# A change to a kernel

A Trainium2 kernel in raw Bass. Each change is traced through the code before it is run; then its result is given, and at the end why.

## The inputs

The reference program's inputs, by name, type and shape:

~~~text
x: float32 [16, 128, 256]
ctx_2048: float32 [16, 128, 256]
L0_attn_weight: float32 [2, 256]
L0_attn_bias: float32 [256]
L0_attn_decay_value: float32 [2, 1]
L0_xattn_decay: float32 [1, 16, 1]
L0_ffn_ln1_w: float32 [256]
L0_ffn_ln2_w: float32 [256]
L0_ffn_wq: float32 [256, 2048]
L0_ffn_wk: float32 [256, 2048]
L0_ffn_wv: float32 [256, 2048]
L0_ffn_wo: float32 [2048, 256]
L0_ffn_gate_w: float32 [16, 256]
L0_ffn_eg_w: float32 [16, 176, 256]
L0_ffn_eu_w: float32 [16, 176, 256]
L0_ffn_ed_w: float32 [16, 256, 176]
L0_ffn_sg_w: float32 [352, 256]
L0_ffn_su_w: float32 [352, 256]
L0_ffn_sd_w: float32 [256, 352]
~~~

## The kernel

This version passes the check below. Parts that the changes do not touch are left out, as marked.

~~~python
from contextlib import ExitStack
import concourse.bass as bass
from concourse import mybir
F32 = mybir.dt.float32
F32R = mybir.dt.float32r
ALU = mybir.AluOpType
ACT = mybir.ActivationFunctionType
P = 128
B, S, D = 16, 128, 256
NT = B * S // P
G = 4
TG = NT // G
N = TG * P
KD = D // P
H, HD = 16, 128
PAIRS = H // 2
STEPS = 2 * G
# ... lines 18 to 23 stand in the diff
WSPLIT = WT - P
SELP = 64
LN_EPS = 1e-5
RMS_EPS = 1e-6
# ... lines 28 to 30 left out
assert NT == B and H % 2 == 0 and CT == JB * BODIES and KD == 2
PRODUCTS = ((0, 0), (0, 1), (1, 0))
def decoder_layer(nc, x, xT, ctxT, bands, ident_in, mask_in, aw, bias, decay, columns, w_att, gateT, w_moe, out):
    with ExitStack() as ctx:
        def sb(name, shape, dt=F32, at=ctx):
            return at.enter_context(nc.sbuf_tensor(name, shape, dt))
        def sem(name):
            return ctx.enter_context(nc.semaphore(name))
        bank = [ctx.enter_context(nc.psum_tensor(f"bank{n}", [P, N], F32)) for n in range(8)]
        xs = sb("xs", [P, NT, D])
        x2 = sb("x2", [P, NT, D])
        xn = sb("xn", [P, NT, D])
        hT = [sb("hT_hi", [P, KD, NT * P], F32R), sb("hT_lo", [P, KD, NT * P], F32R)]
# ... lines 44 to 47 left out
        stats = sb("stats", [P, NT, 6])
        mv = sb("mv", [P, NT, 2])
        var = sb("var", [P, G, 2 * TG])
        std = sb("std", [P, G, 2 * TG])
# ... lines 52 to 57 stand in the diff
        w_qk = [sb("w_qk_hi", [P, 2, 2, KD, HD], F32R), sb("w_qk_lo", [P, 2, 2, KD, HD], F32R)]
        w_v = [sb("w_v_hi", [P, KD, 2 * HD], F32R), sb("w_v_lo", [P, KD, 2 * HD], F32R)]
        w_o = [sb("w_o_hi", [P, 2, D], F32R), sb("w_o_lo", [P, 2, D], F32R)]
        raw_m = sb("raw_m", [P, JB, WT])
        with ExitStack() as first:
            xT_sb = sb("xT_sb", [P, KD, NT * P], at=first)
            ctx_sb = sb("ctx_sb", [P, KD, NT * P], at=first)
            run_sb = sb("run_sb", [P, KD, NT * P], at=first)
            band = sb("band", [P, KD, D], at=first)
            pow0 = sb("pow0", [P, KD, D], at=first)
            pow1 = sb("pow1", [P, KD, D], at=first)
            wsum = sb("wsum", [P, KD, D], at=first)
            w1_row = sb("w1_row", [P, D], at=first)
            bias_row = sb("bias_row", [P, D], at=first)
            dv = sb("dv", [P, 2], at=first)
        with ExitStack() as second:
            v_sb = sb("v_sb", [P, NT, 2 * HD], at=second)
            qT = sb("qT", [P, N], at=second)
            kT = sb("kT", [P, N], at=second)
            pT = sb("pT", [P, N], at=second)
            oT = [sb("oT_hi", [P, G + 1, N], F32R, second), sb("oT_lo", [P, G + 1, N], F32R, second)]
            prob = sb("prob", [P, TG, S], at=second)
            rowmax = sb("rowmax", [P, TG], at=second)
# ... lines 81 to 107 stand in the diff
        ld_xT, ld_x, ld_ctx = (sems(*(f"{n}{g}" for g in range(G))) for n in ("ld_xT", "ld_x", "ld_ctx"))
        ld_qk = sems("ld_qk0", "ld_qk1")
        stored = sem("stored")
        dve_chain, ctx_sq, w_ready, x_bias, xw_done, x_added, run_ready, run_T, x_scanned = sems(
# ... lines 112 to 114 left out
        xn_ready, xn_T, h_hi, h_lo = sems("xn_ready", "xn_T", "h_hi", "h_lo")
        q_done, k_done, s_done, pt_done, o_done, v_done, wo_done = sems(
            "q_done", "k_done", "s_done", "pt_done", "o_done", "v_done", "wo_done")
        q_sbuf, k_sbuf, pt_sbuf, v_sbuf, o_hi, o_lo = sems("q_sbuf", "k_sbuf", "pt_sbuf", "v_sbuf", "o_hi", "o_lo")
        masked, nbias_ready, exp_done, rinv_ready, prob_ready, wo_added = sems(
# ... lines 120 to 122 left out
        squared, gate_split, zeroed, logit_done, centred, lexp_done, cw_ready, cw_T, cwT_ready, x_outer = sems(
            "squared", "gate_split", "zeroed", "logit_done", "centred", "lexp_done", "cw_ready", "cw_T", "cwT_ready", "x_outer")
        wm_hi_ready, wm_ready, g_done, u_done, c_done, d_done = sems(
            "wm_hi_ready", "wm_ready", "g_done", "u_done", "c_done", "d_done")
        silu_ready, gated_ready, hid_ready, hh_hi, hh_lo, acc_added, final_ready = sems(
            "silu_ready", "gated_ready", "hid_ready", "hh_hi", "hh_lo", "acc_added", "final_ready")
        def group_of(n):
            return slice(n * N, (n + 1) * N)
        def cols(n, w=P):
            return slice(n * w, (n + 1) * w)
# ... lines 133 to 141 left out
        LAST = PAIRS * STEPS
# ... lines 143 to 150 left out
        def _(sp):
            def load_group(dst, src, signal, g):
                sp.dma_start(dst[:, :, group_of(g)], src.rearrange("(c p) t -> p c t", p=P)[:, :, group_of(g)]).then_inc(signal[g], 16)
            load_group(ctx_sb, ctxT, ld_ctx, 0)
            load_group(xT_sb, xT, ld_xT, 0)
            sp.dma_start(band[:], bands).then_inc(ld_small, 16)
            sp.dma_start(w1_row[:], row_bcast(aw[1], D)).then_inc(ld_small, 16)
            sp.dma_start(dv[:], row_bcast(decay, 2)).then_inc(ld_small, 16)
            sp.dma_start(vec[:], columns).then_inc(ld_small, 16)
            sp.dma_start(bias_row[:], row_bcast(bias, D)).then_inc(ld_small, 16)
            sp.dma_start(ident[:], ident_in).then_inc(ld_small, 16)
            sp.dma_start(mask[:], mask_in).then_inc(ld_small, 16)
            for g in range(G):
                sp.dma_start(xs[:, tiles(g), :], x.rearrange("t p d -> p t d")[:, tiles(g), :]).then_inc(ld_x[g], 16)
# ... lines 165 to 167 left out
            def load_qk(pair, head):
                sp.dma_start(raw_qk[:, head], w_att[pair, :, cols(head, 2 * KD * HD)].rearrange(
                    "p (a c n) -> p a c n", a=2, c=KD)).then_inc(ld_qk[head], 16)
            def load_v(pair):
                sp.dma_start(raw_v[:], w_att[pair, :, cols(2, 2 * KD * HD)].rearrange(
                    "p (c n) -> p c n", c=KD)).then_inc(ld_v, 16)
            def load_o(pair):
                sp.dma_start(raw_o[:], w_att[pair, :, cols(3, 2 * D)].rearrange(
                    "p (a n) -> p a n", a=2)).then_inc(ld_o, 16)
            load_qk(0, 0)
            load_v(0)
# ... lines 179 to 185 stand in the diff
                load_v(i + 1)
                sp.wait_ge(qk_ready[1], i + 1)
# ... lines 188 to 196 stand in the diff
                sp.wait_ge(final_ready, TG * (g + 1))
                sp.dma_start(out.rearrange("t p d -> p t d")[:, tiles(g), :], xn[:, tiles(g), :]).then_inc(stored, 16)
            sp.wait_ge(stored, 16 * G)
        @block.tensor
        def _(pe):
            def split_matmul(out_ap, pairs, first=True, last=True, **kw):
                n, total = 0, len(pairs) * len(PRODUCTS)
                for stat, mov in pairs:
                    for a, b in PRODUCTS:
                        mm = nc.tensor.matmul(out_ap, stat(a), mov(b), start=first and n == 0,
                                              stop=last and n == total - 1, **kw)
                        n += 1
                return mm
            def attend_decay(g):
                pe.wait_ge(ld_xT[g], 16)
                for t in range(TG * g, TG * (g + 1)):
                    for c in range(KD):
                        mm = nc.tensor.matmul(bank[t // 2][:, cols(t % 2, D)], xT_sb[:, c, cols(t)], wsum[:, c, :],
                                              start=c == 0, stop=c == KD - 1)
                    if t % 2:
                        mm.then_inc(xw_done, 1)
            def turn_sums(g):
                pe.wait_ge(run_ready, g + 1)
                for t in range(TG * g, TG * (g + 1)):
                    if t % 2 == 0:
                        pe.wait_ge(x_added, t // 2 + 1)
                    for c in range(KD):
                        mm = nc.tensor.transpose(bank[t // 2][:, D * (t % 2) + P * c:D * (t % 2) + P * (c + 1)],
                                                 run_sb[:, c, cols(t)], ident[:])
                    if t % 2:
                        mm.then_inc(run_T, 1)
            def turn_normed(g, c, ps):
                for b in range(TG):
                    mm = nc.tensor.transpose(ps[:, cols(b)], xn[:, TG * g + b, cols(c)], ident[:])
                mm.then_inc(xn_T, 1)
# ... lines 232 to 243 left out
            def project(j, which, ps, chunks=range(KD)):
                head, g = j // G, j % G
                for c in chunks:
                    mm = split_matmul(ps[:], [(lambda a: w_qk[a][:, head, which, c, :],
                                               lambda b: hT[b][:, c, group_of(g)])], first=c == 0, last=c == KD - 1)
                return mm
            def weighted_values(n, j):
                head, g = j // G, j % G
                pe.wait_ge(pt_sbuf, n + 1)
                for b in range(TG):
                    mm = nc.tensor.matmul(O_PS[:, cols(b)], v_sb[:, TG * g + b, cols(head)], pT[:, cols(b)],
                                          start=True, stop=True)
                mm.then_inc(o_done, 1)
            def transpose_probs(n):
                pe.wait_ge(prob_ready, n + 1)
                for b in range(TG):
                    mm = nc.tensor.transpose(PT_PS[:, cols(b)], prob[:, b, :], ident[:])
                mm.then_inc(pt_done, 1)
            def values(i, g, first):
                for half in range(2):
                    if g:
                        pe.wait_ge(v_sbuf, 2 * G * i + 2 * (g - 1) + half + 1)
                    elif not first:
                        pe.wait_ge(wo_added, 2 * G * i - 2 + half + 1)
                    for b in range(2):
                        t = TG * g + 2 * half + b
                        mm = split_matmul(VO_PS[half][:, cols(b, D)],
                                          [(lambda a, c=c: hT[a][:, c, cols(t)], lambda m, c=c: w_v[m][:, c, :])
                                           for c in range(KD)])
                    mm.then_inc(v_done, 1)
            def project_out(pair, g):
                pe.wait_ge(o_lo, STEPS * pair + G + g + 1)
                for half in range(2):
                    if g:
                        pe.wait_ge(wo_added, 2 * G * pair + 2 * (g - 1) + half + 1)
                    else:
                        pe.wait_ge(v_sbuf, 2 * G * pair + 2 * (G - 1) + half + 1)
                    for b in range(2):
                        t = 2 * half + b
                        mm = split_matmul(VO_PS[half][:, cols(b, D)],
                                          [(lambda a, h=h: oT[a][:, G if h else g, cols(t)], lambda w, h=h: w_o[w][:, h, :])
                                           for h in range(2)])
                    mm.then_inc(wo_done, 1)
            def attention_step(i, j, first):
# ... lines 288 to 290 left out
                if first and j < G:
                    pe.wait_ge(h_lo, KD * (j + 1))
# ... lines 293 to 299 left out
                project(j, 0, Q_PS, [1]).then_inc(q_done, 1)
                if not first or j >= 1:
                    pe.wait_ge(k_sbuf, n)
                project(j, 1, K_PS).then_inc(k_done, 1)
# ... lines 304 to 309 left out
                if j >= 6:
                    if j == 6:
                        pe.wait_ge(o_ready, i + 1)
                    project_out(i, j - 6)
# ... lines 314 to 317 left out
                for b in range(TG):
                    mm = nc.tensor.matmul(S_PS[:, cols(b)], qT[:, cols(b)], kT[:, cols(b)], start=True, stop=True)
                mm.then_inc(s_done, 1)
            for g in range(G):
                turn_input(g)
# ... lines 323 to 364 stand in the diff
                    for b in range(2):
# ... lines 366 to 417 stand in the diff
            copy, square = ACT.Copy, ACT.Square
            def square_context(g):
                act.wait_ge(ld_ctx[g], 16)
                nc.scalar.activation(ctx_sb[:, :, group_of(g)], ctx_sb[:, :, group_of(g)], square).then_inc(ctx_sq, 1)
# ... lines 422 to 424 left out
            def affine(dst, g, at, ready, count, done):
                act.wait_ge(ready, count)
                for b in range(TG):
                    ins = nc.scalar.activation(dst[:, TG * g + b, :], xs[:, TG * g + b, :], ACT.Identity,
                                               bias=shift[:, g, at + b:at + b + 1], scale=rstd[:, g, at + b:at + b + 1])
                    ins.then_inc(done, 1)
            def high(norm, g, c, ps):
                act.wait_ge(xn_T, norm * G * KD + KD * g + c + 1)
                nc.scalar.activation(hT[0][:, c, group_of(g)], ps[:], copy, scale=lnw[:, norm, c:c + 1]).then_inc(h_hi, 1)
            def weights_high(loaded, value, raw, parts):
                act.wait_ge(loaded, value)
                nc.scalar.activation(parts[0], raw, copy).then_inc(w_hi_ready, 1)
# ... lines 437 to 453 left out
            def exponentials(n):
                act.wait_ge(nbias_ready, n + 1)
                for b in range(TG):
# ... lines 457 to 463 stand in the diff
                act.wait_ge(q_done, n + 1)
                nc.scalar.activation(qT[:], Q_PS[:], copy).then_inc(q_sbuf, 1)
                if j == 0:
                    if not first:
                        act.wait_ge(k_done, n)
                    weights_high(ld_qk[1], 16 * i + 16, *qk_parts(1))
                if j == 2:
# ... lines 471 to 480 stand in the diff
                        act.wait_ge(v_done, 2 * G * i + 2 * (j - 1) + half + 1)
# ... lines 482 to 491 stand in the diff
                    t = TG * g + b
                    ins = nc.scalar.activation(xn[:, t, :], xs[:, t, :], square, accum_out=mv[:, t, 0:1])
                ins.then_inc(squared, 1)
            def stream_root(g):
                square_root(2 * G + g + 1, g, TG)
            def exponentials_of_logits(g):
                act.wait_ge(centred, g + 1)
                nc.scalar.activation(logit[:, tiles(g), :], logit[:, tiles(g), :], ACT.Exp).then_inc(lexp_done, 1)
            def weight_rows(g):
                act.wait_ge(cw_T, g + 1)
# ... lines 502 to 526 stand in the diff
                if not first or s >= 2:
                    act.wait_ge(gated_ready, n - 1)
# ... lines 529 to 539 stand in the diff
                square_root(3 * G + g + 1, g, TG)
# ... lines 541 to 564 stand in the diff
        @block.gpsimd
        def _(pool):
            def weights_low(value, raw, parts, ready):
                pool.wait_ge(w_hi_ready, value)
                nc.gpsimd.tensor_tensor(parts[1], raw, parts[0].bitcast(F32), ALU.subtract).then_inc(ready, 1)
# ... lines 570 to 577 left out
            def second_layernorm(g):
                pool.wait_ge(ln2_ready, g + 1)
                for b in range(TG):
                    t = TG * g + b
                    nc.gpsimd.tensor_scalar(x2[:, t, :], xs[:, t, :], mv[:, t, 0:1], rstd[:, g, b:b + 1],
                                            ALU.subtract, ALU.mult).then_inc(x2_ready, 1)
# ... lines 584 to 590 left out
            weights_low(2, *v_parts(), v_ready)
            second_layernorm(0)
            def normalise(n):
# ... lines 594 to 600 stand in the diff
                if j == 0:
# ... lines 602 to 636 stand in the diff
        @block.vector
        def _(dve):
            chain = [0]
# ... lines 640 to 677 left out
            def shifts(g, at, done):
                nc.vector.scalar_tensor_tensor(shift[:, g, at:at + TG], mv[:, tiles(g), 0], -1.0,
                                               rstd[:, g, at:at + TG], ALU.mult, ALU.mult).then_inc(done, 1)
# ... lines 681 to 706 left out
            def low(norm, g, c, ps):
                dve.wait_ge(h_hi, norm * G * KD + KD * g + c + 1)
                nc.vector.scalar_tensor_tensor(hT[1][:, c, group_of(g)], ps[:], lnw[:, norm, c:c + 1],
                                               hT[0][:, c, group_of(g)].bitcast(F32), ALU.mult, ALU.subtract).then_inc(h_lo, 1)
# ... lines 711 to 736 left out
            def split_outputs(n, j):
# ... lines 738 to 741 left out
                nc.vector.tensor_tensor(oT[1][:, slot, :], O_PS[:], oT[0][:, slot, :].bitcast(F32),
                                        ALU.subtract).then_inc(o_lo, 1)
# ... lines 744 to 746 left out
            def add_outputs(pair, g, first=False):
                for half in range(2):
                    if first:
                        dve.wait_ge(x_copied, 2 * g + half + 1)
                    dve.wait_ge(wo_done, 2 * G * pair + 2 * g + half + 1)
                    nc.vector.tensor_tensor(xs[:, tiles(g, half), :], pair_of(VO_PS[half]), xs[:, tiles(g, half), :],
                                            ALU.add).then_inc(wo_added, 1)
            def attention_step(i, j, first):
                n = STEPS * i + j
                if not first or j >= 2:
                    copy_probs(n - 2)
                if not first or j >= 1:
                    row_bias(n - 1)
                if not first or j >= 2:
                    split_outputs(n - 2, (j - 2) % STEPS)
                if not first or j >= 1:
                    inverse_sum(n - 1)
                dve.wait_ge(k_done, n + 1)
                nc.vector.tensor_copy(kT[:], K_PS[:]).then_inc(k_sbuf, 1)
                if j < 2 and not first:
                    add_outputs(i - 1, j + 2)
                if j >= 6:
                    add_outputs(i, j - 6, first)
# ... lines 770 to 790 stand in the diff
                ts = tiles(g)
                dve.wait_ge(lexp_done, g + 1)
                link(nc.vector.tensor_reduce(lsum[:, ts], logit[:, ts, :], mybir.AxisListType.X, ALU.add))
                link(nc.vector.reciprocal(lsum[:, ts], lsum[:, ts]))
                link(nc.vector.tensor_tensor(logit[:, ts, :], logit[:, ts, :], per_tile(lsum[:, ts]), ALU.mult))
                for t in range(TG * g, TG * (g + 1)):
                    ins = nc.vector.max(best[:, t, :], logit[:, t, :])
                link(ins)
                link(nc.vector.memset(best[:, ts, TOPK:8], -1.0))
                for t in range(TG * g, TG * (g + 1)):
                    ins = nc.vector.match_replace(rest[:, t, :], best[:, t, :], logit[:, t, :], 0.0)
                link(ins)
                link(nc.vector.tensor_tensor(cw[:, ts, :], logit[:, ts, :], rest[:, ts, :], ALU.subtract))
                link(nc.vector.tensor_reduce(csum[:, ts], cw[:, ts, :], mybir.AxisListType.X, ALU.add))
                link(nc.vector.reciprocal(csum[:, ts], csum[:, ts]))
                link(nc.vector.tensor_tensor(cw[:, ts, :], cw[:, ts, :], per_tile(csum[:, ts]), ALU.mult))
                link(nc.vector.tensor_copy(cw_hi[:, ts, :], cw[:, ts, :]))
                dve.wait_ge(zeroed, 1)
                nc.vector.tensor_copy(cw_rows[:, ts, 0:E], cw_hi[:, ts, :].bitcast(F32))
# ... lines 810 to 834 stand in the diff
                dve.wait_ge(d_done, count)
                for half in range(2):
                    ins = nc.vector.tensor_tensor(xs[:, tiles(g, half), :], pair_of(ACC_PS[half]), xs[:, tiles(g, half), :], ALU.add)
                ins.then_inc(acc_added, 1)
            def expert_step(i, s, first):
                g, j, par = s // JB, s % JB, s % 2
                n = MSTEPS * i + s
                dve.wait_ge(silu_ready, n + 1)
                dve.wait_ge(u_done, n + 1)
                nc.vector.tensor_tensor(gated[:, par, :], U_PS[par][:], silu[:, par, :], ALU.mult).then_inc(gated_ready, 1)
                dve.wait_ge(gated_ready, n + 1)
                dve.wait_ge(c_done, n + 1)
                nc.vector.tensor_tensor(hid[:, par, :], CW_PS[:], gated[:, par, :], ALU.mult).then_inc(hid_ready, 1)
                if j == 0 and (not first or g >= 1):
                    add_group(n, (g - 1) % G, 2 * g if first else None)
                dve.wait_ge(hh_hi, n + 1)
                nc.vector.tensor_tensor(hh[1][:, par, :], hid[:, par, :], hh[0][:, par, :].bitcast(F32),
                                        ALU.subtract).then_inc(hh_lo, 1)
            def last_moments(g):
                dve.wait_ge(acc_added, G * (BODIES - 1) + g + 1)
                moments(g)
                nc.vector.tensor_scalar(var[:, g, 0:TG], mv[:, tiles(g), 1], LN_EPS, None, ALU.add).then_inc(var_ready, 1)
            def last_layernorm(g):
                invert(g, TG, 3 * G + g + 1)
                for b in range(TG):
                    t = TG * g + b
                    nc.vector.tensor_scalar(xn[:, t, :], xs[:, t, :], mv[:, t, 0:1], rstd[:, g, b:b + 1],
                                            ALU.subtract, ALU.mult).then_inc(final_ready, 1)
# ... lines 863 to 879 stand in the diff
                    expert_step(i, s, False)
            for s in range(MSTEPS):
                expert_step(BODIES - 1, s, False)
                if s >= JB and s % JB == 1:
                    last_moments(s // JB - 1)
                if s >= JB and s % JB == 3:
                    last_layernorm(s // JB - 1)
# ... lines 887 to 891 left out
def kernel(**inputs):
# ... lines 893 to 922 left out
    low = expert < E
# ... lines 924 to 946 left out
~~~

## The check

Each version is built for the chip and then run in the instruction-level simulator with its race detector on. The run must end, and the outputs must be finite and agree with the reference within bounds. A version can fail by a data race, a semaphore race, a deadlock, NaN or inf, wrong values, a read of memory that it has not written, or a refusal by the build. The simulator fills memory that was never written with NaN and refuses most reads of bytes that still belong to an earlier tile.

## Change 1, to the kernel above

~~~diff
--- before.py
+++ after.py
@@ -18,6 +18,7 @@
 E, TOPK, I, SI = 16, 6, 176, 352
 CT = -(-(E * I + SI) // P)
 JB = 5
+JB_EARLY = 3
 BODIES = CT // JB
 MSTEPS = G * JB
 WT = 2 * KD * P + D + P
@@ -52,6 +53,8 @@
         rstd = sb("rstd", [P, G, 2 * TG])
         shift = sb("shift", [P, G, 2 * TG])
         pause = sb("pause", [P, 1])
+        gate_raw = sb("gate_raw", [P, KD, E])
+        gate_w = [sb("gate_hi", [P, KD, E], F32R), sb("gate_lo", [P, KD, E], F32R)]
         raw_qk = sb("raw_qk", [P, 2, 2, KD, HD])
         raw_v = sb("raw_v", [P, KD, 2 * HD])
         raw_o = sb("raw_o", [P, 2, D])
@@ -81,27 +84,27 @@
             nbias = sb("nbias", [P, TG], at=second)
             rowsum = sb("rowsum", [P, TG], at=second)
             rinv = sb("rinv", [P, TG], at=second)
+            early = second.enter_context(ExitStack())
+            wm = [[sb(f"wm_{part}{j}", [P, w], F32R, early) for j in range(JB_EARLY)] for part, w in (("hi", WT), ("lo", WSPLIT))]
+            logit = sb("logit", [P, NT, E], at=early)
+            lmax = sb("lmax", [P, NT], at=early)
+            lsum = sb("lsum", [P, NT], at=early)
+            csum = sb("csum", [P, NT], at=early)
+            best = sb("best", [P, NT, 8], at=early)
+            rest = sb("rest", [P, NT, E], at=early)
+            cw = sb("cw", [P, NT, E], at=early)
+            cw_hi = sb("cw_hi", [P, NT, E], F32R, early)
+            cw_rows = sb("cw_rows", [P, NT, SELP], at=early)
+            cwT = sb("cwT", [SELP, NT * P], F32R, early)
         with ExitStack() as third:
-            wm = [sb("wm_hi", [P, JB, WT], F32R, third), sb("wm_lo", [P, JB, WSPLIT], F32R, third)]
-            gate_raw = sb("gate_raw", [P, KD, E], at=third)
-            gate_w = [sb("gate_hi", [P, KD, E], F32R, third), sb("gate_lo", [P, KD, E], F32R, third)]
-            logit = sb("logit", [P, NT, E], at=third)
-            lmax = sb("lmax", [P, NT], at=third)
-            lsum = sb("lsum", [P, NT], at=third)
-            csum = sb("csum", [P, NT], at=third)
-            best = sb("best", [P, NT, 8], at=third)
-            rest = sb("rest", [P, NT, E], at=third)
-            cw = sb("cw", [P, NT, E], at=third)
-            cw_hi = sb("cw_hi", [P, NT, E], F32R, third)
-            cw_rows = sb("cw_rows", [P, NT, SELP], at=third)
-            cwT = sb("cwT", [SELP, NT * P], F32R, third)
+            for part, w in enumerate((WT, WSPLIT)):
+                wm[part] += [sb(f"wm_{('hi', 'lo')[part]}{j}", [P, w], F32R, third) for j in range(JB_EARLY, JB)]
             silu = sb("silu", [P, 2, N], at=third)
             gated = sb("gated", [P, 2, N], at=third)
             hid = sb("hid", [P, 2, N], at=third)
             hh = [sb("hh_hi", [P, 2, N], F32R, third), sb("hh_lo", [P, 2, N], F32R, third)]
         Q_PS, K_PS, VO_PS, S_PS, PT_PS, O_PS = bank[0], bank[1], bank[2:4], bank[4], bank[5], bank[6]
-        Q_K_PS = (Q_PS, K_PS)
-        G_PS, U_PS, CW_PS, ACC_PS, R_PS = bank[0:2], bank[2:4], bank[4], bank[5:7], bank[7]
+        G_PS, ACC_PS, U_PS, CW_PS, R_PS = bank[0:2], bank[2:4], bank[4:6], bank[6], bank[7]
         def sems(*names):
             return [sem(n) for n in names]
         ld_small, ld_v, ld_o, ld_moe, ld_gate = sems("ld_small", "ld_v", "ld_o", "ld_moe", "ld_gate")
@@ -179,7 +182,8 @@
             load_qk(0, 1)
             load_o(0)
             sp.dma_start(raw_m[:], w_moe[0]).then_inc(ld_moe, 16)
-            with sp.Fori(0, PAIRS) as i:
+            sp.dma_start(gate_raw[:], gateT).then_inc(ld_gate, 16)
+            with sp.Fori(0, PAIRS - 1) as i:
                 sp.wait_ge(qk_ready[0], i + 1)
                 load_qk(i + 1, 0)
                 sp.wait_ge(v_ready, i + 1)
@@ -188,9 +192,7 @@
                 load_qk(i + 1, 1)
                 sp.wait_ge(o_ready, i + 1)
                 load_o(i + 1)
-            sp.wait_ge(wo_added, 2 * G * PAIRS)
-            sp.dma_start(gate_raw[:], gateT).then_inc(ld_gate, 16)
-            with sp.Fori(1, BODIES + 1) as i:
+            with sp.Fori(1, BODIES) as i:
                 sp.wait_ge(wm_ready, i * JB)
                 sp.dma_start(raw_m[:], w_moe[i]).then_inc(ld_moe, 16)
             for g in range(G):
@@ -323,42 +325,28 @@
             pe.wait_ge(h_lo, KD * G)
             for j in range(STEPS):
                 attention_step(0, j, True)
-            with pe.Fori(1, PAIRS) as i:
+            with pe.Fori(1, PAIRS - 1) as i:
                 for j in range(STEPS):
                     attention_step(i, j, False)
-            weighted_values(LAST - 2, STEPS - 2)
-            transpose_probs(LAST - 1)
-            project_out(PAIRS - 1, 2)
-            weighted_values(LAST - 1, STEPS - 1)
-            def turn_stream(g, banks, free):
+            def turn_stream(g, c, ps, free=None):
                 pe.wait_ge(xn_ready, NT + TG * (g + 1))
-                for c in range(KD):
-                    if free is not None:
-                        pe.wait_ge(*free(c))
-                    turn_normed(g, c, banks[c])
-            def logits(g, ps):
+                if free is not None:
+                    pe.wait_ge(*free)
+                turn_normed(g, c, ps)
+            def logits(g):
                 pe.wait_ge(h_lo, KD * (G + g + 1))
                 if g == 0:
                     pe.wait_ge(gate_split, 2)
                 for b in range(TG):
                     t = TG * g + b
-                    mm = split_matmul(ps[:, cols(b, E)], [(lambda a, c=c: hT[a][:, c, cols(t)],
+                    mm = split_matmul(R_PS[:, cols(b, E)], [(lambda a, c=c: hT[a][:, c, cols(t)],
                                                            lambda m, c=c: gate_w[m][:, c, :]) for c in range(KD)])
                 mm.then_inc(logit_done, 1)
             def turn_weights(g):
                 pe.wait_ge(cw_ready, g + 1)
-                if g:
-                    pe.wait_ge(cwT_ready, g)
                 for b in range(TG):
                     mm = nc.tensor.transpose(R_PS[0:SELP, cols(b)], cw_rows[:, TG * g + b, :], ident[:])
                 mm.then_inc(cw_T, 1)
-            turn_stream(0, Q_K_PS, None)
-            project_out(PAIRS - 1, 3)
-            logits(0, R_PS)
-            turn_stream(1, Q_K_PS, lambda c: (h_lo, KD * G + c + 1))
-            pe.wait_ge(wo_added, 2 * G * PAIRS)
-            logits(1, U_PS[1])
-            turn_weights(0)
             def down(n, j, par):
                 pe.wait_ge(hh_lo, n + 1)
                 for half in range(2):
@@ -366,52 +354,77 @@
                         t = 2 * half + b
                         mm = split_matmul(ACC_PS[half][:, cols(b, D)],
                                           [(lambda a: hh[a][:, par, cols(t)],
-                                            lambda m: wm[m][:, j, 2 * KD * P:2 * KD * P + D])],
+                                            lambda m: wm[m][j][:, 2 * KD * P:2 * KD * P + D])],
                                           first=j == 0 and b == 0, last=j == JB - 1, skip_group_check=True)
                 mm.then_inc(d_done, 1)
-            def expert_step(i, s, first):
+            def gate(i, s, first):
                 g, j, par = s // JB, s % JB, s % 2
-                n = MSTEPS * i + s
                 if g == 0:
                     pe.wait_ge(wm_ready, JB * i + j + 1)
                 if not first or s >= 2:
-                    pe.wait_ge(silu_ready, n - 1)
-                elif s == 1:
-                    pe.wait_ge(h_lo, KD * (G + 2))
-                split_matmul(G_PS[par][:], [(lambda a, c=c: wm[a][:, j, cols(c)],
+                    pe.wait_ge(silu_ready, MSTEPS * i + s - 1)
+                split_matmul(G_PS[par][:], [(lambda a, c=c: wm[a][j][:, cols(c)],
                                              lambda m, c=c: hT[m][:, c, group_of(g)]) for c in range(KD)]).then_inc(g_done, 1)
+            def up(i, s, first):
+                g, j, par = s // JB, s % JB, s % 2
                 if not first or s >= 2:
-                    pe.wait_ge(gated_ready, n - 1)
-                elif s == 1:
-                    pe.wait_ge(centred, 2)
-                split_matmul(U_PS[par][:], [(lambda a, c=c: wm[a][:, j, cols(KD + c)],
+                    pe.wait_ge(gated_ready, MSTEPS * i + s - 1)
+                split_matmul(U_PS[par][:], [(lambda a, c=c: wm[a][j][:, cols(KD + c)],
                                              lambda m, c=c: hT[m][:, c, group_of(g)]) for c in range(KD)]).then_inc(u_done, 1)
+            def weigh(i, s, first):
+                g, j, par = s // JB, s % JB, s % 2
+                n = MSTEPS * i + s
                 if first and j == 0:
                     pe.wait_ge(cwT_ready, g + 1)
                 if not first or s >= 1:
                     pe.wait_ge(hid_ready, n)
-                nc.tensor.matmul(CW_PS[:], wm[0][0:SELP, j, WSPLIT:WT], cwT[:, group_of(g)],
+                nc.tensor.matmul(CW_PS[:], wm[0][j][0:SELP, WSPLIT:WT], cwT[:, group_of(g)],
                                  start=True, stop=True).then_inc(c_done, 1)
                 if not first or s >= 1:
                     if j == 1 and (not first or g >= 1):
                         pe.wait_ge(acc_added, G * i + g)
                     down(n - 1, (j - 1) % JB, 1 - par)
+            for j in range(STEPS):
+                attention_step(PAIRS - 1, j, False)
+            turn_stream(0, 0, R_PS)
+            turn_stream(0, 1, Q_PS)
+            weighted_values(LAST - 2, STEPS - 2)
+            project_out(PAIRS - 1, 2)
+            transpose_probs(LAST - 1)
+            logits(0)
+            weighted_values(LAST - 1, STEPS - 1)
+            gate(0, 0, True)
+            project_out(PAIRS - 1, 3)
+            up(0, 0, True)
+            gate(0, 1, True)
+            turn_weights(0)
+            up(0, 1, True)
+            turn_stream(1, 0, R_PS, (cwT_ready, 1))
+            pe.wait_ge(wo_added, 2 * G * PAIRS)
             for s in range(MSTEPS):
-                expert_step(0, s, True)
                 g, j = s // JB, s % JB
-                if s == 0:
-                    turn_weights(1)
-                if g < 2 and j == 2:
-                    turn_stream(g + 2, (R_PS, R_PS), lambda c: (h_lo, KD * (G + g + 2) + 1) if c else (cwT_ready, g + 2))
-                if g < 2 and j == 3:
-                    logits(g + 2, R_PS)
-                if 1 <= g < 3 and j == 0:
-                    turn_weights(g + 1)
+                if s >= 2:
+                    gate(0, s, True)
+                    up(0, s, True)
+                if g + 1 < G:
+                    if j == 0 and g:
+                        turn_stream(g + 1, 0, R_PS)
+                    if j == 1:
+                        turn_stream(g + 1, 1, R_PS, (h_lo, KD * (G + g + 1) + 1))
+                    if j == 2:
+                        logits(g + 1)
+                    if j == 4:
+                        turn_weights(g + 1)
+                weigh(0, s, True)
             with pe.Fori(1, BODIES - 1) as i:
                 for s in range(MSTEPS):
-                    expert_step(i, s, False)
+                    gate(i, s, False)
+                    up(i, s, False)
+                    weigh(i, s, False)
             for s in range(MSTEPS):
-                expert_step(BODIES - 1, s, False)
+                gate(BODIES - 1, s, False)
+                up(BODIES - 1, s, False)
+                weigh(BODIES - 1, s, False)
             down(MLAST - 1, JB - 1, 1)
         @block.scalar
         def _(act):
@@ -457,7 +470,7 @@
                     ins = nc.scalar.activation(prob[:, b, :], prob[:, b, :], ACT.Exp, bias=nbias[:, b:b + 1],
                                                scale=SCALE, accum_out=rowsum[:, b:b + 1])
                 ins.then_inc(exp_done, 1)
-            def attention_step(i, j, first):
+            def attention_step(i, j, first, last=False):
                 n = STEPS * i + j
                 if not first or j >= 1:
                     exponentials(n - 1)
@@ -471,10 +484,10 @@
                     if not first:
                         act.wait_ge(wo_done, 2 * G * i)
                     weights_high(ld_o, 16 * i + 16, *o_parts())
-                if j == 4:
+                if j == 4 and not last:
                     act.wait_ge(k_done, n)
                     weights_high(ld_qk[0], 16 * i + 32, *qk_parts(0))
-                if j == 5:
+                if j == 5 and not last:
                     weights_high(ld_v, 16 * i + 32, *v_parts())
                 if 1 <= j <= G:
                     for half in range(2):
@@ -482,10 +495,9 @@
                         nc.scalar.activation(v_sb[:, tiles(j - 1, half), :], pair_of(VO_PS[half]), copy).then_inc(v_sbuf, 1)
             for j in range(STEPS):
                 attention_step(0, j, True)
-            with act.Fori(1, PAIRS) as i:
+            with act.Fori(1, PAIRS - 1) as i:
                 for j in range(STEPS):
                     attention_step(i, j, False)
-            exponentials(LAST - 1)
             def sum_squares(g):
                 act.wait_ge(wo_added, 2 * G * (PAIRS - 1) + 2 * (g + 1))
                 for b in range(TG):
@@ -502,25 +514,25 @@
                 nc.scalar.activation(cwT[:, group_of(g)], R_PS[0:SELP, :], copy).then_inc(cwT_ready, 1)
             def expert_weights_high(body, j):
                 act.wait_ge(ld_moe, body * 16 + 16)
-                nc.scalar.activation(wm[0][:, j, :], raw_m[:, j, :], copy).then_inc(wm_hi_ready, 1)
+                nc.scalar.activation(wm[0][j][:], raw_m[:, j, :], copy).then_inc(wm_hi_ready, 1)
+            for j in range(STEPS):
+                attention_step(PAIRS - 1, j, False, last=True)
+                if j == 3:
+                    act.wait_ge(ld_gate, 16)
+                    nc.scalar.activation(gate_w[0][:], gate_raw[:], copy).then_inc(gate_split, 1)
+                if 4 <= j < 4 + JB_EARLY:
+                    expert_weights_high(0, j - 4)
             sum_squares(0)
+            stream_root(0)
+            exponentials(LAST - 1)
+            high(1, 0, 0, R_PS)
+            high(1, 0, 1, Q_PS)
             sum_squares(1)
-            stream_root(0)
+            exponentials_of_logits(0)
             stream_root(1)
-            for c in range(KD):
-                high(1, 0, c, Q_K_PS[c])
-            act.wait_ge(ld_gate, 16)
-            nc.scalar.activation(gate_w[0][:], gate_raw[:], copy).then_inc(gate_split, 1)
-            expert_weights_high(0, 0)
-            expert_weights_high(0, 1)
-            for c in range(KD):
-                high(1, 1, c, Q_K_PS[c])
-            exponentials_of_logits(0)
-            expert_weights_high(0, 2)
-            exponentials_of_logits(1)
-            expert_weights_high(0, 3)
             weight_rows(0)
-            def expert_step(i, s, first):
+            act.wait_ge(wo_done, 2 * G * PAIRS)
+            def expert_step(i, s, first, last=False):
                 g, j, par = s // JB, s % JB, s % 2
                 n = MSTEPS * i + s
                 act.wait_ge(g_done, n + 1)
@@ -529,11 +541,12 @@
                 nc.scalar.activation(silu[:, par, :], G_PS[par][:], ACT.Silu).then_inc(silu_ready, 1)
                 act.wait_ge(hid_ready, n + 1)
                 nc.scalar.activation(hh[0][:, par, :], hid[:, par, :], copy).then_inc(hh_hi, 1)
-                if s == 0:
-                    if not first:
-                        act.wait_ge(d_done, n)
+                if first and s < JB - JB_EARLY:
+                    expert_weights_high(i, JB_EARLY + s)
+                if s == 0 and not first:
+                    act.wait_ge(d_done, n)
                     expert_weights_high(i, JB - 1)
-                if s > MSTEPS - JB:
+                if s > MSTEPS - JB and not last:
                     act.wait_ge(d_done, n)
                     expert_weights_high(i + 1, j - 1)
             def root(g):
@@ -541,24 +554,22 @@
             for s in range(MSTEPS):
                 expert_step(0, s, True)
                 g, j = s // JB, s % JB
-                if s == 0:
-                    weight_rows(1)
-                if g < 2 and j == 0:
-                    sum_squares(g + 2)
-                if g < 2 and j == 1:
-                    stream_root(g + 2)
-                if g < 2 and j == 2:
-                    for c in range(KD):
-                        high(1, g + 2, c, R_PS)
-                if g < 2 and j == 3:
-                    exponentials_of_logits(g + 2)
-                if 1 <= g < 3 and j == 0:
-                    weight_rows(g + 1)
+                if g + 1 < G:
+                    if j < KD:
+                        high(1, g + 1, j, R_PS)
+                    if j == 1 and g + 2 < G:
+                        sum_squares(g + 2)
+                    if j == 2:
+                        exponentials_of_logits(g + 1)
+                        if g + 2 < G:
+                            stream_root(g + 2)
+                    if j == 4:
+                        weight_rows(g + 1)
             with act.Fori(1, BODIES - 1) as i:
                 for s in range(MSTEPS):
                     expert_step(i, s, False)
             for s in range(MSTEPS):
-                expert_step(BODIES - 1, s, False)
+                expert_step(BODIES - 1, s, False, last=True)
                 if s >= JB and s % JB == 2:
                     root(s // JB - 1)
             root(G - 1)
@@ -594,7 +605,7 @@
                 pool.wait_ge(rinv_ready, n + 1)
                 nc.gpsimd.tensor_tensor(prob[:], prob[:], rinv[:].rearrange("p (b o) -> p b o", o=1).to_broadcast([P, TG, S]),
                                         ALU.mult).then_inc(prob_ready, 1)
-            def attention_step(i, j, first):
+            def attention_step(i, j, first, last=False):
                 n = STEPS * i + j
                 if not first or j >= 1:
                     normalise(n - 1)
@@ -602,35 +613,36 @@
                     weights_low(4 * i + 3, *qk_parts(1), qk_ready[1])
                 if j == 2:
                     weights_low(4 * i + 4, *o_parts(), o_ready)
-                if j == 4:
+                if j == 4 and not last:
                     weights_low(4 * i + 5, *qk_parts(0), qk_ready[0])
-                if j == 5:
+                if j == 5 and not last:
                     weights_low(4 * i + 6, *v_parts(), v_ready)
             for j in range(STEPS):
                 attention_step(0, j, True)
                 if 1 <= j < G:
                     second_layernorm(j)
-            with pool.Fori(1, PAIRS) as i:
+            with pool.Fori(1, PAIRS - 1) as i:
                 for j in range(STEPS):
                     attention_step(i, j, False)
-            normalise(LAST - 1)
             def expert_weights_low(body, j):
                 pool.wait_ge(wm_hi_ready, body * JB + j + 1)
-                nc.gpsimd.tensor_tensor(wm[1][:, j, :], raw_m[:, j, 0:WSPLIT], wm[0][:, j, 0:WSPLIT].bitcast(F32),
+                nc.gpsimd.tensor_tensor(wm[1][j][:], raw_m[:, j, 0:WSPLIT], wm[0][j][:, 0:WSPLIT].bitcast(F32),
                                         ALU.subtract).then_inc(wm_ready, 1)
             def outer_residual(g):
                 pool.wait_ge(xn_ready, NT + TG * (g + 1))
                 for half in range(2):
                     nc.gpsimd.tensor_tensor(xs[:, tiles(g, half), :], xs[:, tiles(g, half), :], x2[:, tiles(g, half), :],
                                             ALU.add).then_inc(x_outer, 1)
-            pool.wait_ge(wo_added, 2 * G * PAIRS)
             nc.gpsimd.memset(cw_rows[:], 0.0).then_inc(zeroed, 1)
-            for j in range(JB):
+            for j in range(STEPS):
+                attention_step(PAIRS - 1, j, False, last=True)
+                if 4 <= j < 4 + JB_EARLY:
+                    expert_weights_low(0, j - 4)
+            normalise(LAST - 1)
+            for j in range(JB_EARLY, JB):
                 expert_weights_low(0, j)
-                if j < G:
-                    outer_residual(j) if j < 2 else None
-            outer_residual(2)
-            outer_residual(3)
+            for g in range(G):
+                outer_residual(g)
             with pool.Fori(1, BODIES) as i:
                 for j in range(JB):
                     expert_weights_low(i, j)
@@ -770,21 +782,22 @@
             for j in range(STEPS):
                 attention_step(0, j, True)
             dve.wait_ge(x_copied, 2 * G)
-            with dve.Fori(1, PAIRS) as i:
+            with dve.Fori(1, PAIRS - 1) as i:
                 for j in range(STEPS):
                     attention_step(i, j, False)
-            def stream_scale(g):
+            def stream_variance(g):
                 dve.wait_ge(squared, g + 1)
                 nc.vector.tensor_scalar(var[:, g, 0:TG], mv[:, tiles(g), 0], 1.0 / D, RMS_EPS, ALU.mult, ALU.add).then_inc(var_ready, 1)
+            def stream_scale(g):
                 invert(g, TG, 2 * G + g + 1)
                 for b in range(TG):
                     t = TG * g + b
                     nc.vector.tensor_scalar(xn[:, t, :], xs[:, t, :], rstd[:, g, b:b + 1], None, ALU.mult).then_inc(xn_ready, 1)
             def per_tile(ap):
                 return ap.rearrange("p (t o) -> p t o", o=1).to_broadcast([P, TG, E])
-            def centre(g, ps):
+            def centre(g):
                 dve.wait_ge(logit_done, g + 1)
-                found = ps[:, 0:TG * E].rearrange("p (t e) -> p t e", e=E)
+                found = R_PS[:, 0:TG * E].rearrange("p (t e) -> p t e", e=E)
                 link(nc.vector.tensor_reduce(lmax[:, tiles(g)], found, mybir.AxisListType.X, ALU.max))
                 nc.vector.tensor_tensor(logit[:, tiles(g), :], found, per_tile(lmax[:, tiles(g)]), ALU.subtract).then_inc(centred, 1)
             def route(g):
@@ -810,25 +823,27 @@
                 nc.vector.memset(cw_rows[:, ts, E:E + 1], 1.0)
                 nc.vector.tensor_tensor(cw_rows[:, ts, SELP // 2:SELP // 2 + E], cw[:, ts, :], cw_hi[:, ts, :].bitcast(F32),
                                         ALU.subtract).then_inc(cw_ready, 1)
+            for j in range(STEPS):
+                attention_step(PAIRS - 1, j, False)
+                if j == 4:
+                    dve.wait_ge(gate_split, 1)
+                    nc.vector.tensor_tensor(gate_w[1][:], gate_raw[:], gate_w[0][:].bitcast(F32), ALU.subtract).then_inc(gate_split, 1)
+            stream_variance(0)
+            stream_scale(0)
             copy_probs(LAST - 2)
             row_bias(LAST - 1)
             split_outputs(LAST - 2, STEPS - 2)
             inverse_sum(LAST - 1)
-            stream_scale(0)
+            low(1, 0, 0, R_PS)
+            low(1, 0, 1, Q_PS)
             add_outputs(PAIRS - 1, 2)
+            stream_variance(1)
             copy_probs(LAST - 1)
+            centre(0)
             split_outputs(LAST - 1, STEPS - 1)
+            route(0)
             stream_scale(1)
             add_outputs(PAIRS - 1, 3)
-            for c in range(KD):
-                low(1, 0, c, Q_K_PS[c])
-            dve.wait_ge(gate_split, 1)
-            nc.vector.tensor_tensor(gate_w[1][:], gate_raw[:], gate_w[0][:].bitcast(F32), ALU.subtract).then_inc(gate_split, 1)
-            for c in range(KD):
-                low(1, 1, c, Q_K_PS[c])
-            centre(0, R_PS)
-            centre(1, U_PS[1])
-            route(0)
             def add_group(count, g, ready=None):
                 if ready is not None:
                     dve.wait_ge(x_outer, ready)
@@ -863,17 +878,17 @@
             for s in range(MSTEPS):
                 expert_step(0, s, True)
                 g, j = s // JB, s % JB
-                if s == 0:
-                    route(1)
-                if g < 2 and j == 1:
-                    stream_scale(g + 2)
-                if g < 2 and j == 2:
-                    for c in range(KD):
-                        low(1, g + 2, c, R_PS)
-                if g < 2 and j == 3:
-                    centre(g + 2, R_PS)
-                if g < 2 and j == 4:
-                    route(g + 2)
+                if g + 1 < G:
+                    if j < KD:
+                        low(1, g + 1, j, R_PS)
+                    if j == 2:
+                        if g + 2 < G:
+                            stream_variance(g + 2)
+                        centre(g + 1)
+                    if j == 3:
+                        route(g + 1)
+                        if g + 2 < G:
+                            stream_scale(g + 2)
             dve.wait_ge(x_outer, 2 * G)
             with dve.Fori(1, BODIES - 1) as i:
                 for s in range(MSTEPS):
~~~

### Trace

1. Hunks in diff order.
 - Constants: `JB_EARLY = 3`.
 - Allocation: `gate_raw`/`gate_w` go to the base. `early` nests in `second` and holds `wm[..][0..2]`, the routing tiles and `cwT`. `third` keeps `wm[..][3..4]`, silu, gated, hid and hh.
 - PSUM: G banks 0-1, ACC 2-3, U 4-5, CW 6, R 7.
 - SP: gate load early; pair loads 1..7, moe loads 1..4.
 - PE: last pair peeled; `gate`/`up`/`weigh` split; `turn_stream` takes one chunk and an optional `free`; new interleave on `R_PS`.
 - ACT, Pool, DVE: last pair peeled, on ACT and Pool with `last=True`; early expert weights; stream, logit and weight-row work moved.

2. Space. P=128, NT=16, N=512, WT=896, WSPLIT=768.
 - `second` without `early`: 16384 (v_sb) + 6144 (qT, kT, pT) + 20480 (oT) + 2048 (prob) + 64 = 45120.
 - `early`: 3·3584 + 3·3072 = 19968, plus 1024 + 192 + 512 + 3072 + 4096 + 8192 = 17088, so 37056. Sum 82176.
 - `third`: 7168 + 6144 + 20480 = 33792. `first`: 59400.
 - Printed base: xs, x2, xn 49152; hT 32768; stats to pause 1028; gate 384; raws 8192; split weights 16384; raw_m 17920; total 125828.
 - Printed total 208004 against about 208 KiB per the Trainium skill's SBUF page. The left-out lines 44 to 47 must fit in about 4,800 bytes. Their contents are not printed, but one ident and one mask tile are 512 bytes each. No overflow is shown.

3. Does `third` overwrite live `early` data? `third` ends at 33792 and `early` starts no lower than 45120. No overlap.

4. Does `third` overwrite live `second` data? `wm[..][3..4]` cover 0..13312 (v_sb), silu 13312..17408, gated to 21504, hid to 25600, hh to 33792 (oT). ACT writes `wm[0][3]` and silu after `act.wait_ge(wo_done, 2 * G * PAIRS)`. The Trainium skill's TensorE page says matmuls complete in program order, so `wo_done` 64 covers `weighted_values(LAST - 1)` too. Pool writes `wm[1][3]` after `wm_hi_ready` 4, DVE writes gated after `silu_ready` 1; both follow that wait. Closed.

5. Loads. `Fori(0, PAIRS - 1)` gives pairs 1..7, matching the last consumer values. BODIES = 25//5 = 5; moe loads 0..4, Pool bodies 0..4, ACT skips body 5 through `not last`. `wm_hi_ready` runs 1,2,3 in the last pair, then 4 at s=0 and 5 at s=1. Counts agree.

6. Is there a cycle at the switch from attention? PE `turn_stream(0, 0, R_PS)` needs `xn_ready` 20, from DVE `stream_scale(0)`, which needs ACT `stream_root(0)`, which needs `squared` 1 after `wo_added` 58. That comes from `add_outputs(7, 0)` at j=6. ACT and DVE both place this before the tail of attention.
 Next, `inverse_sum(63)` needs `exponentials(63)`, which needs `row_bias(63)`: ordered. `transpose_probs(63)` needs Pool `normalise(63)`, behind `expert_weights_low(0, 2)`, fed by ACT at j=6. `logits(0)` needs `h_lo` 10, given before DVE reaches `copy_probs(63)`. `turn_weights(0)` needs `route(0)`, which needs `lexp_done` 1, which needs `centred` 1. Every link goes forward.

7. Bank reuse at the switch.
 - Bank 0 (`gate(0, 0)`): high and low of Q_PS are covered by `h_lo` 10 in `logits(0)`.
 - Bank 4 (`up(0, 0)`): DVE `row_bias(63)` precedes `o_lo` 64, awaited by `project_out(7, 3)`.
 - Bank 5 (`up(0, 1)`): `pt_sbuf` 64 was awaited.
 - Bank 6: `o_lo` 64. Banks 2-3: `pe.wait_ge(wo_added, 2 * G * PAIRS)`.
 The new bank map is guarded there.

8. Bank 7, first trips. `turn_stream(0,0)` writes; readers are high and low, closed by `h_lo` 10 before `logits(0)`. `centre(0)` reads; `turn_weights(0)` waits `cw_ready` 1, later on DVE. `weight_rows(0)` reads on ACT; `turn_stream(1, 0, R_PS, (cwT_ready, 1))` waits for it. At s=1, `turn_stream(1,1)` waits `h_lo` 11, the low of chunk 0. At s=2, `logits(1)` waits `h_lo` 12. At s=4, `turn_weights(1)` waits `cw_ready` 2, after `centre(1)`. All closed so far.

9. Bank 7, s=5 (g=1, j=0). PE runs `gate(0,5)`, `up(0,5)`, then `turn_stream(g + 1, 0, R_PS)` with `free=None`. The last reader is ACT `weight_rows(1)`, which reads `R_PS[0:SELP, :]` at g=0, j=4 after `expert_step(0, 4)` and signals `cwT_ready` 2. Does any PE wait imply that signal?
 - `gate(0,5)`: `silu_ready >= 4`, the silu of s=3.
 - `up(0,5)`: `gated_ready >= 4`, DVE at s=3.
 - `weigh(0,4)`: `hid_ready` 4; `down(3, ...)`: `hh_lo` 4, hence `hh_hi` 4. All belong to s=3.
 - `turn_stream`: `xn_ready` 16+12 = 28, from DVE `stream_scale(2)` at j=3, which needs ACT `stream_root(2)` at j=2. Both are earlier than ACT's j=4 block.
 - `turn_normed` has no wait.
 The wait that would imply it, `pe.wait_ge(cwT_ready, g + 1)` with value 2, stands in `weigh(0,5)`, after the transposes. The removed `turn_weights` and `turn_stream` waits on `cwT_ready` have no replacement here.

10. Can the reverse order hold, ACT always first? ACT cannot reach `weight_rows(1)` before `hid_ready` 5, which needs `c_done` 5 from `weigh(0,4)`. After that, PE runs `down`, gate, up and the transposes with no dependence on ACT's step 4. So a PE write and an ACT read of bank 7 are unordered, on the same 64 partitions. Timing may keep them apart, but no semaphore does. Besides the overwritten-data risk, the Trainium skill's PSUM page makes two engines in one bank and quadrant at once a collision.

11. Repetition: s=10 calls `turn_stream(3, 0, R_PS)` against `weight_rows(2)` with the same gap; `silu_ready` 9 and `xn_ready` 32 come from before ACT's s=9 block. At s=15, `g + 1 < G` is false and nothing is written.

12. Rest. `gate_w`: ACT at j=3 increments `gate_split`, DVE waits 1 and makes 2, PE waits 2. `cw_rows` memset precedes `zeroed`, awaited in `route`. `outer_residual(g)` waits `xn_ready` for its group, so the xs reads of `stream_scale` and the squares come earlier. These are sound.

13. Weighing: no build fault, deadlock or wrong count was found. The one fault is the unguarded reuse of bank 7 at s=5, present on the dependence graph whatever the timing, so a race detector should report it. Forecast: a data race between the PE transpose into `R_PS` and the ACT copy into `cwT`.

Verdict before the run: it fails with a data race (chance of passing: 7 in 100).

### Result

The version failed with a data race.

~~~text
PsumBankConflict: PSUM bank conflict (core 0): Activation READ(bank7) and the earlier PE WRITE(bank7) both use PSUM bank 7, partitions 0-31, and nothing orders them: the earlier instruction is PE instruction #3367 and engine Activation is only synchronized with PE instructions through #3341.
Prior Instruction I-1913 :  PE Matmult out=[dt.float32@bank7_set+128:[[512, 128], [1, 128]]] in=[dt.float32@ident_set:[[128, 128], [1, 128]], dt.float32@xn_set+2304:[[4096, 128], [1, 128]]] start_tensor_calc=True stop_tensor_calc=True is_transpose=True tile_size=(128, 128) tile_position=(0, 0) 
Current Instruction I-4111 : ACT Activation wait:S[cw_T]>=2 out=[dt.float32r@cwT_set+512:[[2048, 64], [1, 512]]] in=[dt.float32@bank7_set:[[512, 64], [1, 512]], 0, 1, 0] func=ActivationFunctionType.Copy  update:S[cwT_ready]++1
~~~

## Trying a fix

Step 9 found this: I-1913 reads xn at 2304, tile 9, the transpose of `turn_stream(2, 0, R_PS)`; I-4111, waiting `cw_T` 2, is `weight_rows(1)`. PE needs `cwT_ready` 2 before writing bank 7, and 3 at s=10 (step 11); one argument supplies both.

~~~diff
--- before.py
+++ after.py
@@ -409,5 +409,5 @@
                 if g + 1 < G:
                     if j == 0 and g:
-                        turn_stream(g + 1, 0, R_PS)
+                        turn_stream(g + 1, 0, R_PS, (cwT_ready, g + 1))
                     if j == 1:
                         turn_stream(g + 1, 1, R_PS, (h_lo, KD * (G + g + 1) + 1))
~~~

`free` becomes `cwT_ready` 2 at s=5 and 3 at s=10, so each read by `weight_rows(g)` precedes the next transpose. The wait closes no cycle: ACT needs only `cw_T` and `c_done` from the previous PE step, already issued. `weigh` later waits for the same values, so no count changes and no space is added. The remaining risk is a second race that the first one hid, perhaps at a left-out line; none was found in the printed ones. Chance of passing: 86 in 100.

The patched version passed the check.

The run confirms that with the wait the check meets no race in bank 7; the patched version was not run on a chip. The patch cures the fault and keeps the change, giving up only the overlap of the s=5 and s=10 transposes with `weight_rows`. The forecast's "ACT needs only `cw_T` and `c_done`" is false: `expert_step` on ACT also waits `g_done` and `hid_ready`, and `c_done` is awaited by DVE; both come from work issued earlier.

## Why change 1 failed

The rule is in the Trainium skill's PSUM page: accesses by two engines to one bank and quadrant must be ordered by a semaphore. Before the change, `pe.wait_ge(cwT_ready, g)` in `turn_weights` and the `cwT_ready` value in `free` ordered PE's reuse behind ACT's read.

On a chip, the late read would copy stream values into `cwT`, and an overlap would raise `PSUM_COLLISION`, so the result on a chip can be wrong. That was not run.

The trace in hindsight. Steps 9 and 10 decided it, and both hold: step 9 found the wait that stands too late, and step 10 showed that the opposite order is not forced either.

Step 10 left open whether timing keeps the pair apart; the message shows the PE write came before the ACT read. Step 11's second site, s=10, is mended by the same line of the patched version, with value 3.

Step 2's total of 208004 leaves about 4,800 bytes for left-out lines, and the build accepted it. Step 7 took what `row_bias` and `copy_probs` read from left-out bodies; the patched version supports its closings in the simulator only.

To carry over. When one PSUM bank is passed among several uses and a reuse is moved or given a default of no wait, find for every trip the last access, read or write, on each other engine, and check that a wait before the new write implies that access's completion. A wait on the same semaphore later in the queue does not protect that write.
